# A change to a kernel

A Trainium2 kernel in Tile. Each change is traced through the code before it is run; then its result is given, and at the end why.

## The inputs

The reference program's inputs, by name, type and shape:

~~~text
L0_attn_x: float32 [16, 256, 128]
L0_attn_Wq: float32 [1024, 128]
L0_attn_Wk: float32 [256, 128]
L0_attn_Wv: float32 [256, 128]
L0_attn_Wo: float32 [128, 1024]
L0_attn_qA: float32 [8, 128]
L0_attn_qB: float32 [1024, 8]
L0_attn_kA: float32 [8, 128]
L0_attn_kB: float32 [256, 8]
L0_attn_vA: float32 [8, 128]
L0_attn_vB: float32 [256, 8]
L0_attn_oA: float32 [8, 1024]
L0_attn_oB: float32 [128, 8]
L0_ffn_router_w: float32 [8, 128]
L0_ffn_router_b: float32 [8]
L0_ffn_lang_w: float32 [4, 128]
L0_ffn_lang_b: float32 [4]
L0_ffn_w1: float32 [8, 128, 512]
L0_ffn_b1: float32 [8, 512]
L0_ffn_w2: float32 [8, 512, 128]
L0_ffn_b2: float32 [8, 128]
L1_attn_W_qkv: float32 [128, 384]
L1_attn_b_qkv: float32 [384]
L1_attn_W_out: float32 [128, 128]
L1_attn_b_out: float32 [128]
L1_ffn_gw: float32 [128, 32]
L1_ffn_gb: float32 [32]
L1_ffn_w1: float32 [32, 128, 64]
L1_ffn_b1: float32 [32, 64]
L1_ffn_w3: float32 [32, 128, 64]
L1_ffn_b3: float32 [32, 64]
L1_ffn_w2: float32 [32, 64, 128]
L1_ffn_b2: float32 [32, 128]
L1_ffn_sw1: float32 [128, 128]
L1_ffn_sb1: float32 [128]
L1_ffn_sw3: float32 [128, 128]
L1_ffn_sb3: float32 [128]
L1_ffn_sw2: float32 [128, 128]
L1_ffn_sb2: float32 [128]
~~~

## The kernel

This version passes the check below.

~~~python
import math
from contextlib import ExitStack
import concourse.bass as bass
import concourse.tile as tile
from concourse import mybir
from concourse.ap import dram_disjoint_views
from concourse._compat import with_exitstack
F32 = mybir.dt.float32
F32R = mybir.dt.float32r
BF16 = mybir.dt.bfloat16
I32 = mybir.dt.int32
U32 = mybir.dt.uint32
AF = mybir.ActivationFunctionType
ALU = mybir.AluOpType
AX = mybir.AxisListType
PSUM = bass.MemoryType.PSUM
DRAM = bass.MemoryType.DRAM
SP = mybir.EngineType.SP
P = 128
NB = 16
NT = 32
T = NT * P
D = 128
EPS = 1e-5
HQ, HKV, HD = 16, 4, 64
E0, K0, F0, SL0 = 8, 2, 512, 256
S0 = T * K0 // SL0 + E0
R0 = T + SL0
W0 = 2 * F0 + 4 + D
H1, D1 = 16, 8
E1, K1, F1, SL1 = 32, 4, 64, 128
S1 = T * K1 // SL1 + E1
R1 = T + SL1
W1 = 4 * F1 + 1
def bc(ap, shape):
    return ap.to_broadcast(shape)
class Plan:
    def __init__(self):
        self.acts = []
    def at(self, t, fn, *args):
        self.acts.append((t, len(self.acts), fn, args))
    def steps(self, t, dt, gen, n):
        for k in range(n - 1):
            self.at(t + k * dt, next, gen, None)
        self.at(t + (n - 1) * dt, lambda: list(gen))
    def run(self):
        for _, _, fn, args in sorted(self.acts, key=lambda z: z[:2]):
            fn(*args)
@with_exitstack
def mk_kernel(ctx, tc, a, out, stop=None):
    nc = tc.nc
    V, A, G, PE = nc.vector, nc.scalar, nc.gpsimd, nc.tensor
    const = ctx.enter_context(tc.tile_pool(name="const", bufs=1))
    ps = ctx.enter_context(tc.tile_pool(name="ps", bufs=6, space=PSUM))
    psa = ctx.enter_context(tc.tile_pool(name="psa", bufs=2, space=PSUM))
    class _Small:
        pool = None
        def tile(self, *args, **kw):
            return self.pool.tile(*args, **kw)
    small = _Small()
    def small_pool(c, name):
        small.pool = c.enter_context(tc.tile_pool(name=name, bufs=3))
    def bank(tag, shape):
        if tag == "av":
            t = psa.tile([P, 512], F32, tag="av", name="av")
        else:
            t = ps.tile([P, 512], F32, tag="b", name="b")
        n = 1
        for s in shape:
            n *= s
        v = t[:, :n]
        if len(shape) == 2:
            v = v.rearrange("p (a b) -> p a b", a=shape[0])
        elif len(shape) == 3:
            v = v.rearrange("p (a b c) -> p a b c", a=shape[0], b=shape[1])
        return v
    def load(name, shape, src, eng=None, dt=F32):
        t = const.tile(shape, dt, name=name, tag=name)
        (eng or nc.sync).dma_start(t, src)
        return t
    ident = load("ident", [P, P], a["c_ident"])
    x_sb = const.tile([P, NT, D], F32, name="x_sb")
    xin = a["x"].rearrange("(t p) d -> p t d", p=P)
    for c in range(8):
        nc.sync.dma_start(x_sb[:, 4 * c : 4 * c + 4, :], xin[:, 4 * c : 4 * c + 4, :])
    upper = const.tile([P, P], BF16, name="upper")
    ones = const.tile([P, P], BF16, name="ones")
    V.memset(ones, 1.0)
    half = const.tile([P, 8], F32, name="half")
    V.memset(half, -0.5)
    iota = load("iota", [P, 40], a["c_iota"])
    V.tensor_copy(upper, load("upf", [P, P], a["c_upper"]))
    zero = const.tile([P, SL0 // P * D], F32, name="zero")
    V.memset(zero, 0.0)
    def ln_stats(src):
        st = small.tile([P, 2, 6], F32, name="st")
        mv = small.tile([P, 2, 2], F32, name="mv")
        rs = small.tile([P, 2], F32, name="rs")
        for i in range(2):
            V.bn_stats(st[:, i, :], src[:, i, :])
            V.bn_aggr(mv[:, i, :], st[:, i, :])
        G.tensor_scalar(rs, mv[:, :, 1], EPS, None, ALU.add)
        G.tensor_tensor(rs, rs, half[:, 0:2], ALU.pow)
        return mv, rs
    def ln_apply(src, mv, rs, tag, pool):
        h = pool.tile([P, 2, D], F32, name=tag, tag=tag)
        for i in range(2):
            V.tensor_scalar(h[:, i, :], src[:, i, :], mv[:, i, 0:1], rs[:, i : i + 1],
                            ALU.subtract, ALU.mult)
        return h
    def transpose2(h, tag):
        pt = bank(tag, [2, P])
        for i in range(2):
            PE.transpose(pt[:, i, :], h[:, i, :], ident)
        return pt
    def split_T(h, pool, tag):
        pt = transpose2(h, "m")
        hi = pool.tile([P, 2, P], F32R, name=tag + "h", tag=tag + "h")
        lo = pool.tile([P, 2, P], F32R, name=tag + "l", tag=tag + "l")
        A.copy(hi, pt)
        V.tensor_tensor(lo, pt, hi.bitcast(F32), ALU.subtract)
        return hi, lo
    def split(pool, w, shape, name):
        hi = pool.tile(shape, F32R, name=name + "_h", tag=name + "_h")
        lo = pool.tile(shape, F32R, name=name + "_l", tag=name + "_l")
        A.copy(hi, w)
        V.tensor_tensor(lo, w, hi.bitcast(F32), ALU.subtract)
        return hi, lo
    def route_common(Ek, Kk, ix, carry, tabs, b, h, views, sfx):
        pos_all, posf_all, ixf_all = tabs
        ixf = ixf_all[:, 2 * b : 2 * b + 2, :]
        V.tensor_copy(ixf, ix[:, :, 0:Kk])
        oh = small.tile([P, 2, Kk, Ek], F32, name="oh" + sfx)
        for i in range(2):
            V.tensor_tensor(oh[:, i], bc(iota[:, None, 0:Ek], [P, Kk, Ek]),
                            bc(ixf[:, i, :, None], [P, Kk, Ek]), ALU.is_equal)
        mk = small.tile([P, 2, Ek], BF16, name="mk" + sfx)
        if Kk == 2:
            V.tensor_tensor(mk, oh[:, :, 0, :], oh[:, :, 1, :], ALU.add)
        else:
            with nc.allow_low_precision("0/1 counts are exact in bfloat16"):
                V.tensor_reduce(mk, oh.rearrange("p i k e -> p i e k"), AX.X, ALU.add)
        yield
        rk = bank("m", [3, Ek])
        PE.matmul(rk[:, 0, :], upper, mk[:, 0, :], start=True, stop=True)
        PE.matmul(rk[:, 1, :], upper, mk[:, 1, :], start=True, stop=False)
        PE.matmul(rk[:, 1, :], ones, mk[:, 0, :], start=False, stop=True)
        PE.matmul(rk[:, 2, :], ones, mk[:, 0, :], start=True, stop=False)
        PE.matmul(rk[:, 2, :], ones, mk[:, 1, :], start=False, stop=True)
        yield
        pf = small.tile([P, 2, Ek], F32, name="pf" + sfx)
        V.tensor_tensor(pf, rk[:, 0:2, :], bc(carry[:, None, :], [P, 2, Ek]), ALU.add)
        V.tensor_tensor(carry, rk[:, 2, :], carry, ALU.add)
        pm = small.tile([P, 2, Kk, Ek], F32, name="pm" + sfx)
        for i in range(2):
            V.tensor_tensor(pm[:, i], oh[:, i], bc(pf[:, i, None, :], [P, Kk, Ek]), ALU.mult)
        pr = posf_all[:, 2 * b : 2 * b + 2, :]
        V.tensor_reduce(pr, pm, AX.X, ALU.add)
        V.tensor_copy(pos_all[:, 2 * b : 2 * b + 2, :], pr)
        for i in range(2):
            for k in range(Kk):
                yield
                n = (2 * b + i) * Kk + k
                G.indirect_dma_start(
                    out=views[n],
                    out_offset=bass.IndirectOffsetOnAxis(
                        ap=pos_all[:, 2 * b + i, k : k + 1], axis=0),
                    in_=h[:, i, :], in_offset=None)
    def slot_table(Ek, Rk, SLk, Sk, carry, basev, views, nv0, sfx):
        sh = int(math.log2(SLk))
        ng = (Sk + P - 1) // P
        cur = small.tile([1, Ek], I32, name="cur" + sfx)
        V.tensor_copy(cur, carry[0:1, :])
        _, tails = nc.values_load_multi_w_load_instructions(
            cur[0:1, :], engines=[SP], min_val=0, max_val=Ek * Rk - SLk,
            skip_runtime_bounds_check_because="counts are at most the token count")
        for e, v in enumerate(tails):
            nc.sync.dma_start(
                views[nv0 + e][bass.ds(v, SLk), :].rearrange("(p i) d -> p (i d)", p=P),
                zero[:, : SLk // P * D])
        cnt = small.tile([P, Ek], F32, name="cnt" + sfx)
        V.tensor_tensor(cnt, carry, basev, ALU.subtract)
        V.tensor_scalar(cnt, cnt, float(SLk - 1), None, ALU.add)
        ci = small.tile([P, Ek], I32, name="ci" + sfx)
        V.tensor_copy(ci, cnt)
        V.tensor_scalar(ci, ci, sh, None, ALU.arith_shift_right)
        nt = small.tile([P, Ek], F32, name="nt" + sfx)
        V.tensor_copy(nt, ci)
        cum = small.tile([P, Ek], F32, name="cum" + sfx)
        one = small.tile([P, Ek], F32, name="one" + sfx)
        V.memset(one, 1.0)
        V.tensor_tensor_scan(cum, one, nt, 0.0, ALU.mult, ALU.add)
        dl = small.tile([P, Ek], F32, name="dl" + sfx)
        V.tensor_tensor(dl, cum, nt, ALU.subtract)
        V.scalar_tensor_tensor(dl, dl, float(SLk), basev, ALU.mult, ALU.subtract)
        tab = small.tile([P, ng, 2], F32, name="tab" + sfx)
        cmp = small.tile([P, ng, Ek], F32, name="cmp" + sfx)
        prod = small.tile([P, ng, Ek], F32, name="prod" + sfx)
        ev = small.tile([P, ng], F32, name="ev" + sfx)
        jv = small.tile([P, ng], F32, name="jv" + sfx)
        va = small.tile([P, ng], F32, name="va" + sfx)
        sv = iota[:, 32 : 32 + ng]
        for g in range(ng):
            V.tensor_scalar(cmp[:, g, :], cum, sv[:, g : g + 1], None, ALU.is_le)
        V.tensor_tensor(prod, cmp, bc(nt[:, None, :], [P, ng, Ek]), ALU.mult)
        V.tensor_reduce(ev, cmp, AX.X, ALU.add)
        V.tensor_reduce(jv, prod, AX.X, ALU.add)
        V.tensor_tensor(jv, sv, jv, ALU.subtract)
        V.tensor_scalar(va, ev, float(Ek), float(SLk), ALU.is_lt, ALU.mult)
        V.tensor_tensor(jv, jv, va, ALU.mult)
        V.scalar_tensor_tensor(tab[:, :, 0], ev, float(Rk), jv, ALU.mult, ALU.add)
        V.tensor_scalar(tab[:, :, 1], ev, float(Ek - 1), None, ALU.min)
        tp = bank("m", [ng, 128])
        for g in range(ng):
            PE.transpose(tp[0:2, g, :], tab[:, g, :], ident)
        ti = small.tile([2, ng * P], I32, name="ti" + sfx)
        V.tensor_copy(ti, tp[0:2].rearrange("p a b -> p (a b)"))
        t1 = small.tile([1, ng * P], I32, name="tr" + sfx)
        nc.sync.dma_start(t1, ti[1:2, :])
        return [ti[0:1, :], t1], dl
    def y_positions(Ek, Kk, tabs, dl, sfx):
        pos_all, posf_all, ixf_all = tabs
        CH = 256 // Ek
        for c in range(NT * Kk // CH):
            sl = lambda t: t.rearrange("p t k -> p (t k)")[:, c * CH : (c + 1) * CH]
            oh = small.tile([P, CH, Ek], F32, name="yo" + sfx)
            V.tensor_tensor(oh, bc(iota[:, None, 0:Ek], [P, CH, Ek]),
                            bc(sl(ixf_all)[:, :, None], [P, CH, Ek]), ALU.is_equal)
            V.tensor_tensor(oh, oh, bc(dl[:, None, :], [P, CH, Ek]), ALU.mult)
            ad = small.tile([P, CH], F32, name="ya" + sfx)
            V.tensor_reduce(ad, oh, AX.X, ALU.add)
            V.tensor_tensor(sl(pos_all), sl(posf_all), ad, ALU.add)
    def slot_regs(rows, s, n, lim):
        vals = []
        for r, t in enumerate(rows):
            _, v = nc.values_load_multi_w_load_instructions(
                t[0:1, s : s + n], engines=[SP], min_val=0, max_val=lim[r],
                skip_runtime_bounds_check_because="slot tables are bounded by construction")
            vals.append(v)
        return vals
    xb0 = nc.dram_tensor("xb0", [E0 * R0 + SL0, D], F32, kind="Internal").ap()
    yb0 = nc.dram_tensor("yb0", [S0 * SL0, D], F32, kind="Internal").ap()
    xv0 = dram_disjoint_views(xb0, NT * K0 + E0 + 1)
    base0 = load("base0", [P, E0], a["c_base0"])
    carry0 = load("carry0", [P, E0], a["c_base0"])
    pos0 = const.tile([P, NT, K0], I32, name="pos0")
    posf0 = const.tile([P, NT, K0], F32, name="posf0")
    ixf0 = const.tile([P, NT, K0], F32, name="ixf0")
    tabs0 = (pos0, posf0, ixf0)
    wgt0 = const.tile([P, NT, K0], F32, name="wgt0")
    nc.sync.dma_start(
        xv0[NT * K0 + E0][E0 * R0 : E0 * R0 + SL0, :].rearrange("(p i) d -> p (i d)", p=P), zero)
    with ExitStack() as c0:
        wp = c0.enter_context(tc.tile_pool(name="w0", bufs=1))
        wqh = wp.tile([P, HQ * HD], F32R, name="wqh")
        wql = wp.tile([P, HQ * HD], F32R, name="wql")
        wkvh = wp.tile([P, 512], F32R, name="wkvh")
        wkvl = wp.tile([P, 512], F32R, name="wkvl")
        wo = wp.tile([P, 8, D], F32, name="wo")
        with tc.tile_pool(name="prep", bufs=1) as pp:
            def lt(name, shape, src):
                t = pp.tile(shape, F32, name=name, tag=name)
                nc.sync.dma_start(t, src)
                return t
            wq = lt("wq", [P, 1024], a["wqT"])
            wkv = lt("wkv", [P, 512], a["wkvT"])
            wo_in = lt("wo_in", [P, 8, D], a["woT"])
            qa = lt("qa", [8, P], a["qA"])
            ka = lt("ka", [8, P], a["kA"])
            va_ = lt("va_", [8, P], a["vA"])
            oa = lt("oa", [8, 1024], a["oA"])
            qb = lt("qb", [8, 1024], a["qBT"])
            kb = lt("kb", [8, 256], a["kBT"])
            vb = lt("vb", [8, 256], a["vBT"])
            ob = lt("ob", [8, P], a["oBT"])
            for c in range(2):
                lp = bank("m", [512])
                PE.matmul(lp, qa, qb[:, c * 512 : (c + 1) * 512], start=True, stop=True)
                sl = wq[:, c * 512 : (c + 1) * 512]
                V.scalar_tensor_tensor(sl, lp, 2.0, sl, ALU.mult, ALU.add)
            lp = bank("m", [512])
            PE.matmul(lp[:, 0:256], ka, kb, start=True, stop=True)
            PE.matmul(lp[:, 256:512], va_, vb, start=True, stop=True)
            V.scalar_tensor_tensor(wkv, lp, 2.0, wkv, ALU.mult, ALU.add)
            for c in range(2):
                lp = bank("m", [4, P])
                for j in range(4):
                    jj = 4 * c + j
                    PE.matmul(lp[:, j, :], oa[:, jj * P : (jj + 1) * P], ob, start=True, stop=True)
                V.scalar_tensor_tensor(wo[:, 4 * c : 4 * c + 4, :], lp, 2.0,
                                       wo_in[:, 4 * c : 4 * c + 4, :], ALU.mult, ALU.add)
            A.copy(wqh, wq)
            V.tensor_tensor(wql, wq, wqh.bitcast(F32), ALU.subtract)
            A.copy(wkvh, wkv)
            V.tensor_tensor(wkvl, wkv, wkvh.bitcast(F32), ALU.subtract)
        wk = c0.enter_context(tc.tile_pool(name="wk0", bufs=2))
        w3 = c0.enter_context(tc.tile_pool(name="wk03", bufs=3))
        small_pool(c0, "sm0")
        def ld(name, shape, src):
            t = wp.tile(shape, F32, name=name, tag=name)
            nc.sync.dma_start(t, src)
            return t
        cq = ld("cq", [P, 2, HD], a["c_cq"])
        sq = ld("sq", [P, 2, HD], a["c_sq"])
        ck = ld("ck", [P, 2, HD], a["c_ck"])
        sk = ld("sk", [P, 2, HD], a["c_sk"])
        rw = ld("rw", [P, 12], a["rw"])
        rb = ld("rb", [P, 12], a["rb"])
        rdd = [nc.dram_tensor(f"rdd{i}", [4, 256], F32, kind="Internal").ap() for i in range(4)]
        pl = Plan()
        def rope(src, nh, ct, st, i, key):
            t1 = wk.tile([P, nh, HD], F32, name="t1", tag="t1" + key)
            t2 = wk.tile([P, nh, HD], F32, name="t2", tag="t2" + key)
            V.tensor_tensor(t1, src, bc(ct[:, i, None, :], [P, nh, HD]), ALU.mult)
            V.tensor_tensor(t2[:, :, 0:32], src[:, :, 32:64],
                            bc(st[:, i, None, 0:32], [P, nh, 32]), ALU.mult)
            V.tensor_tensor(t2[:, :, 32:64], src[:, :, 0:32],
                            bc(st[:, i, None, 32:64], [P, nh, 32]), ALU.mult)
            return t1, t2
        def proj(hi, lo, i, wh, wl, c0_, n):
            pq = bank("m", [n])
            cs = slice(c0_, c0_ + n)
            PE.matmul(pq, hi[:, i, :], wh[:, cs], start=True, stop=False)
            PE.matmul(pq, lo[:, i, :], wh[:, cs], start=False, stop=False)
            PE.matmul(pq, hi[:, i, :], wl[:, cs], start=False, stop=True)
            return pq
        def plan_qkv(b):
            t0 = HQ * b
            r = {}
            xb = x_sb[:, 2 * b : 2 * b + 2, :]
            def stats():
                r["mv"], r["rs"] = ln_stats(xb)
            def norm():
                r["h"] = ln_apply(xb, r["mv"], r["rs"], "h", wk)
            def tr():
                r["hi"], r["lo"] = split_T(r["h"], wk, "hT")
                r["V"] = w3.tile([P, 2, 256], F32, name="VT", tag="VT")
            pl.at(t0 - 18.6, stats)
            pl.at(t0 - 17.6, norm)
            pl.at(t0 - 17.1, tr)
            def kv(i):
                pk = proj(r["hi"], r["lo"], i, wkvh, wkvl, 0, 512)
                A.copy(r["V"][:, i, :], pk[:, 256:512])
                r["kt", i] = rope(pk[:, 0:256].rearrange("p (h d) -> p h d", h=HKV),
                                  HKV, ck, sk, i, "k")
            def kadd(i):
                t1, t2 = r["kt", i]
                G.tensor_tensor(t1, t1, t2, ALU.add)
                kh = wk.tile([P, HKV, 2, HD], F32, name="kh", tag="kh")
                r["k", 0, i] = kh
            def khi(i):
                kb_ = bc(r["kt", i][0][:, :, None, :], [P, HKV, 2, HD])
                A.copy(r["k", 0, i].bitcast(F32R), kb_)
            def klo(i):
                kb_ = bc(r["kt", i][0][:, :, None, :], [P, HKV, 2, HD])
                kl = wk.tile([P, HKV, 2, HD], F32, name="kl", tag="kl")
                G.tensor_tensor(kl, kb_, r["k", 0, i], ALU.subtract)
                r["k", 1, i] = kl
            def ktr(w, c):
                if c == 0:
                    nm_ = "KL" if w else "KH"
                    r[nm_] = wk.tile([P, HKV, 256], F32R, name=nm_, tag=nm_)
                dst = r["KL"] if w else r["KH"]
                pt = bank("m", [2, 2, P])
                for hh in range(2):
                    for i in range(2):
                        PE.transpose(pt[:, hh, i, :], r["k", w, i][:, 2 * c + hh, :, :]
                                     .rearrange("p a b -> p (a b)"), ident)
                A.copy(dst[:, 2 * c : 2 * c + 2, :], pt.rearrange("p a b c -> p a (b c)"))
            for i in range(2):
                t = t0 - 15.6 + i
                pl.at(t, kv, i)
                pl.at(t + 0.8, kadd, i)
                pl.at(t + 1.7, khi, i)
                pl.at(t + 2.2, klo, i)
            for n, (w, c) in enumerate(((0, 0), (0, 1), (1, 0), (1, 1))):
                pl.at(t0 - 11.1 + n, ktr, w, c)
            def q(c, i):
                pq = proj(r["hi"], r["lo"], i, wqh, wql, c * 512, 512)
                r["qt", i] = rope(pq.rearrange("p (h d) -> p h d", h=8), 8, cq, sq, i, f"q{i}")
                r["q", i] = wk.tile([P, 8, 2, HD], F32, name="qs", tag=f"qs{i}")
            def qadd(c, i):
                t1, t2 = r["qt", i]
                G.tensor_tensor(r["q", i][:, :, 0, :].bitcast(F32R), t1, t2, ALU.add)
            def qsub(c, i):
                t1, t2 = r["qt", i]
                G.tensor_tensor(t1, t1, r["q", i][:, :, 0, :], ALU.subtract)
            def qlo(c, i):
                t1, t2 = r["qt", i]
                G.tensor_tensor(r["q", i][:, :, 1, :], t1, t2, ALU.add)
            def qtr(c, d):
                if c == 0 and d == 0:
                    r["T1"] = wk.tile([P, HQ, 256], F32R, name="T1", tag="T1")
                pt = bank("m", [2, 2, P])
                for hh in range(2):
                    for i in range(2):
                        PE.transpose(pt[:, hh, i, :], r["q", i][:, 2 * d + hh, :, :]
                                     .rearrange("p a b -> p (a b)"), ident)
                h0 = 8 * c + 2 * d
                A.copy(r["T1"][:, h0 : h0 + 2, :], pt.rearrange("p a b c -> p a (b c)"))
            for c, tq in ((0, -13.6), (1, -7.6)):
                for i in range(2):
                    t = t0 + tq + i
                    pl.at(t, q, c, i)
                    pl.at(t + 0.8, qadd, c, i)
                    pl.at(t + 1.5, qsub, c, i)
                    pl.at(t + 2.2, qlo, c, i)
                for d in range(4):
                    pl.at(t0 + tq + 4.0 + 0.5 * d, qtr, c, d)
            return r
        def plan_heads(b, r):
            t0 = HQ * b
            def sc(h):
                if h == 0:
                    r["ao"] = wk.tile([P, 8, 256], F32, name="ao", tag="ao")
                g = h // 4
                if h % 4 == 0:
                    r["den", g] = small.tile([P, 2, 4], F32, name="den")
                sp = bank("s", [2, 256])
                for i in range(2):
                    lh = r["T1"][:, h, i * P : (i + 1) * P]
                    PE.matmul(sp[:, i, :], lh, r["KH"][:, g, :], start=True, stop=False)
                    PE.matmul(sp[:, i, :], lh, r["KL"][:, g, :], start=False, stop=True)
                r["s", h] = sp
            def mx(h):
                nm = small.tile([P, 2], F32, name="nm")
                V.tensor_reduce(nm, r["s", h], AX.X, ALU.max, negate=True)
                r["nm", h] = nm
            def ex(h):
                pr = w3.tile([P, 2, 256], F32, name="pr", tag="pr")
                den = r["den", h // 4]
                for i in range(2):
                    A.activation(pr[:, i, :], r["s", h][:, i, :], AF.Exp,
                                 bias=r["nm", h][:, i : i + 1],
                                 accum_out=den[:, i, h % 4 : h % 4 + 1])
                r["p", h] = pr
            def trp(h):
                tp = bank("t", [2, 256])
                for kt in range(2):
                    for i in range(2):
                        PE.transpose(tp[:, kt, i * P : (i + 1) * P],
                                     r["p", h][:, i, kt * P : (kt + 1) * P], ident)
                r["tp", h] = tp
            def cp(h):
                pt = w3.tile([P, 2, 256], F32, name="pt", tag="pt", bufs=4)
                if h % 2 == 0:
                    V.tensor_copy(pt, r["tp", h])
                else:
                    A.copy(pt, r["tp", h])
                r["pt", h] = pt
            def avm(h):
                g, j = h // 4, (h % 4) // 2
                if j == 0:
                    r["av", g] = bank("av", [2, 256])
                for kt in range(2):
                    for e in range(2):
                        PE.matmul(r["av", g][64 * e : 64 * e + 64, j, :],
                                  r["V"][:, kt, g * HD : (g + 1) * HD],
                                  r["pt", h - 1 + e][:, kt, :], start=(kt == 0), stop=(kt == 1))
            def rcp(g):
                rd = small.tile([P, 2, 4], F32, name="rd")
                V.reciprocal(rd, r["den", g])
                r["rd", g] = rd
            def rtr(g):
                rt = bank("m", [256])
                for i in range(2):
                    PE.transpose(rt[0:4, i * P : (i + 1) * P], r["rd", g][:, i, :], ident)
                r4 = small.tile([4, 256], F32, name="r4")
                A.copy(r4, rt[0:4, :])
                dv = rdd[(b * HKV + g) % 4]
                nc.sync.dma_start(dv, r4)
                bcn = w3.tile([P, 2, 256], F32, name="bcn", tag="bcn")
                for s in range(2):
                    nc.sync.dma_start(bcn[64 * s : 64 * s + 64, :, :],
                                      bass.AP(dv.tensor, dv.offset + s * 256,
                                              [[0, 64], [512, 2], [1, 256]]))
                r["bcn", g] = bcn
            def nrm(g):
                V.tensor_tensor(r["ao"][:, 2 * g : 2 * g + 2, :], r["av", g], r["bcn", g],
                                ALU.mult)
            for h in range(HQ):
                n = t0 + h
                pl.at(n, sc, h)
                pl.at(n + 0.45, mx, h)
                pl.at(n + 0.9, ex, h)
                pl.at(n + 2.2, trp, h)
                pl.at(n + 2.5, cp, h)
                if h % 2 == 1:
                    pl.at(n + 3.7, avm, h)
            for g in range(HKV):
                n = t0 + 4 * g + 3
                pl.at(n + 1.6, rcp, g)
                pl.at(n + 2.3, rtr, g)
                pl.at(n + 6.0, nrm, g)
            def outp(i):
                if i == 0:
                    r["po"] = bank("m", [2, D])
                for j in range(8):
                    PE.matmul(r["po"][:, i, :], r["ao"][:, j, i * P : (i + 1) * P], wo[:, j, :],
                              start=(j == 0), stop=(j == 7))
            def res():
                xb = x_sb[:, 2 * b : 2 * b + 2, :]
                V.tensor_tensor(xb, r["po"], xb, ALU.add)
            pl.at(t0 + 21.6, outp, 0)
            pl.at(t0 + 22.1, outp, 1)
            pl.at(t0 + 22.6, res)
            pl.steps(t0 + 23.6, 0.8, route0(b), 12)
        def route0(b):
            xb = x_sb[:, 2 * b : 2 * b + 2, :]
            mv, rs = ln_stats(xb)
            yield
            h = ln_apply(xb, mv, rs, "h2", w3)
            yield
            pt = transpose2(h, "m")
            hT = wk.tile([P, 2, P], F32, name="h2T", tag="h2T")
            A.copy(hT, pt)
            yield
            lg = bank("m", [2, 12])
            for i in range(2):
                PE.matmul(lg[:, i, :], hT[:, i, :], rw, start=True, stop=True)
            L = small.tile([P, 2, 12], F32, name="L")
            V.tensor_tensor(L, lg, bc(rb[:, None, :], [P, 2, 12]), ALU.add)
            m4 = small.tile([P, 2], F32, name="m4")
            V.tensor_reduce(m4, L[:, :, 8:12], AX.X, ALU.max, negate=True)
            e4 = small.tile([P, 2, 4], F32, name="e4")
            V.tensor_tensor(e4, L[:, :, 8:12], bc(m4[:, :, None], [P, 2, 4]), ALU.add)
            yield
            A.activation(e4, e4, AF.Exp)
            yield
            s4 = small.tile([P, 2], F32, name="s4")
            V.tensor_reduce(s4, e4, AX.X, ALU.add)
            V.reciprocal(s4, s4)
            lp5 = small.tile([P, 2, 5], F32, name="lp5")
            V.memset(lp5[:, :, 4:5], 0.0)
            V.tensor_tensor(lp5[:, :, 0:4], e4, bc(s4[:, :, None], [P, 2, 4]), ALU.mult)
            ew = small.tile([P, 2, 4], F32, name="ew")
            V.tensor_tensor(ew, lp5[:, :, 0:4], lp5[:, :, 1:5], ALU.add)
            L2 = small.tile([P, 2, 8], F32, name="L2")
            for q in range(2):
                V.scalar_tensor_tensor(L2[:, :, 4 * q : 4 * q + 4], ew, 0.1,
                                       L[:, :, 4 * q : 4 * q + 4], ALU.mult, ALU.add)
            m8 = small.tile([P, 2], F32, name="m8")
            V.tensor_reduce(m8, L2, AX.X, ALU.max, negate=True)
            e8 = small.tile([P, 2, 8], F32, name="e8")
            V.tensor_tensor(e8, L2, bc(m8[:, :, None], [P, 2, 8]), ALU.add)
            yield
            A.activation(e8, e8, AF.Exp)
            yield
            s8 = small.tile([P, 2], F32, name="s8")
            V.tensor_reduce(s8, e8, AX.X, ALU.add)
            V.reciprocal(s8, s8)
            V.tensor_tensor(e8, e8, bc(s8[:, :, None], [P, 2, 8]), ALU.mult)
            v8 = small.tile([P, 2, 8], F32, name="v8")
            ix = small.tile([P, 2, 8], U32, name="ix")
            for i in range(2):
                V.max(v8[:, i, :], e8[:, i, :])
                V.max_index(ix[:, i, :], v8[:, i, :], e8[:, i, :])
            sw = small.tile([P, 2], F32, name="sw")
            V.tensor_tensor(sw, v8[:, :, 0], v8[:, :, 1], ALU.add)
            V.reciprocal(sw, sw)
            V.tensor_tensor(wgt0[:, 2 * b : 2 * b + 2, :], v8[:, :, 0:2],
                            bc(sw[:, :, None], [P, 2, 2]), ALU.mult)
            yield from route_common(E0, K0, ix, carry0, tabs0, b, h, xv0, "0")
        for b in range(NB):
            plan_heads(b, plan_qkv(b))
        with tc.manual_schedule():
            pl.run()
        if stop == "a0":
            nc.sync.dma_start(out.rearrange("(t p) d -> p t d", p=P), x_sb)
            return
    with ExitStack() as c0:
        small_pool(c0, "sm0b")
        rows0, dl0 = slot_table(E0, R0, SL0, S0, carry0, base0, xv0, NT * K0, "0")
        y_positions(E0, K0, tabs0, dl0, "0")
        wr = c0.enter_context(tc.tile_pool(name="wr0", bufs=3))
        wk = c0.enter_context(tc.tile_pool(name="f0", bufs=2))
        GRP = 8
        for s in range(S0):
            if s % GRP == 0:
                xr, er = slot_regs(rows0, s, GRP, (E0 * R0, E0 - 1))
            j = s % GRP
            xg = wr.tile([P, 2, D], F32, name="xg")
            nc.sync.dma_start(xg, xb0[bass.ds(xr[j], SL0), :].rearrange("(p i) d -> p i d", p=P))
            wt = wr.tile([P, W0], F32, name="wt")
            nc.sync.dma_start(wt, a["rec0"][bass.ds(er[j], 1), :, :].rearrange("a p f -> p (a f)"))
            w1h, w1l = split(wk, wt[:, 0:F0], [P, F0], "w1")
            hi, lo = split_T(xg, wk, "xT")
            hT = wk.tile([P, 4, 256], F32, name="hTT")
            for c in range(2):
                pu = bank("s", [2, 256])
                for m in range(2):
                    cs = slice((2 * c + m) * P, (2 * c + m + 1) * P)
                    PE.matmul(pu[:, m, :], w1h[:, cs], hi, start=True, stop=False)
                    PE.matmul(pu[:, m, :], w1h[:, cs], lo, start=False, stop=False)
                    PE.matmul(pu[:, m, :], w1l[:, cs], hi, start=False, stop=True)
                for m in range(2):
                    q = 2 * c + m
                    A.activation(hT[:, q, :], pu[:, m, :], AF.Gelu,
                                 bias=wt[:, 2 * F0 + q : 2 * F0 + q + 1])
            py = bank("t", [2, D])
            for i in range(2):
                for q in range(4):
                    PE.matmul(py[:, i, :], hT[:, q, i * P : (i + 1) * P],
                              wt[:, F0 + q * D : F0 + (q + 1) * D],
                              start=(q == 0), stop=(q == 3))
            yg = wr.tile([P, 2, D], F32, name="yg")
            V.tensor_tensor(yg, py, bc(wt[:, None, 2 * F0 + 4 : W0], [P, 2, D]), ALU.add)
            nc.sync.dma_start(
                yb0[s * SL0 : (s + 1) * SL0, :].rearrange("(p i) d -> p i d", p=P), yg)
    xb1 = nc.dram_tensor("xb1", [E1 * R1 + SL1, D], F32, kind="Internal").ap()
    yb1 = nc.dram_tensor("yb1", [S1 * SL1, D], F32, kind="Internal").ap()
    xv1 = dram_disjoint_views(xb1, NT * K1 + E1 + 1)
    base1 = load("base1", [P, E1], a["c_base1"])
    carry1 = load("carry1", [P, E1], a["c_base1"])
    pos1 = const.tile([P, NT, K1], I32, name="pos1")
    posf1 = const.tile([P, NT, K1], F32, name="posf1")
    ixf1 = const.tile([P, NT, K1], F32, name="ixf1")
    tabs1 = (pos1, posf1, ixf1)
    wgt1 = const.tile([P, NT, K1], F32, name="wgt1")
    const1 = ctx.enter_context(tc.tile_pool(name="const1", bufs=1))
    h4T = const1.tile([P, NB, 2, P], F32, name="h4T")
    nc.sync.dma_start(xv1[NT * K1 + E1][E1 * R1 : E1 * R1 + SL1, :], zero[:, 0:D])
    with ExitStack() as c1:
        wp = c1.enter_context(tc.tile_pool(name="w1", bufs=1))
        wk = c1.enter_context(tc.tile_pool(name="wk1", bufs=2))
        w3 = c1.enter_context(tc.tile_pool(name="wk13", bufs=3))
        small_pool(c1, "sm1")
        def ld(name, shape, src):
            t = wp.tile(shape, F32, name=name, tag=name)
            nc.sync.dma_start(t, src)
            return t
        wqkv = ld("wqkv", [P, 384], a["wqkv"])
        wqkh, wqkl = split(wp, wqkv, [P, 384], "wqkv")
        bq = ld("bq", [1, 384], a["bqkv"])
        bqh, bql = split(wp, bq, [1, 384], "bq")
        on1 = wp.tile([1, P], F32R, name="on1")
        V.memset(on1.bitcast(F32), 1.0)
        wout = ld("wout", [P, D], a["wout"])
        bout = ld("bout", [P, D], a["bout"])
        gw = ld("gw", [P, E1], a["gw"])
        gb = ld("gb", [P, E1], a["gb"])
        NBUF = 2
        QS, KS, VS = [], [], []
        for n in range(NBUF):
            for lst, nm_ in ((QS, "QS"), (KS, "KS"), (VS, "VS")):
                t = wp.tile([P, 2, H1, 32], F32, name=f"{nm_}{n}")
                V.memset(t, 0.0)
                lst.append(t)
            V.memset(KS[n][:, :, :, 0:1], 1.0)
            V.memset(KS[n][:, :, :, 25:26], 1.0)
            V.memset(VS[n][:, :, :, 8:9], 1.0)
        def stackT(src, tag):
            dst = wk.tile([P, 4, 256], F32R, name=tag, tag=tag)
            for c in range(2):
                pt = bank("m", [2, 2, P])
                for gg in range(2):
                    g = 2 * c + gg
                    for i in range(2):
                        PE.transpose(pt[:, gg, i, :], src[:, i, 4 * g : 4 * g + 4, :]
                                     .rearrange("p a b -> p (a b)"), ident)
                A.copy(dst[:, 2 * c : 2 * c + 2, :], pt.rearrange("p a b c -> p a (b c)"))
            return dst
        def l1_attn(b):
            qs, ks, vs = QS[b % NBUF], KS[b % NBUF], VS[b % NBUF]
            xb = x_sb[:, 2 * b : 2 * b + 2, :]
            for i in range(2):
                for k in range(K0):
                    yk = w3.tile([P, D], F32, name="yk", tag=f"yk{k}")
                    G.indirect_dma_start(
                        out=yk, out_offset=None, in_=yb0,
                        in_offset=bass.IndirectOffsetOnAxis(
                            ap=pos0[:, 2 * b + i, k : k + 1], axis=0))
                    V.scalar_tensor_tensor(xb[:, i, :], yk, wgt0[:, 2 * b + i, k : k + 1],
                                           xb[:, i, :], ALU.mult, ALU.add)
            mv, rs = ln_stats(xb)
            h = ln_apply(xb, mv, rs, "h3", wk)
            hi, lo = split_T(h, wk, "hT1")
            for i in range(2):
                pq = bank("m", [384])
                PE.matmul(pq, hi[:, i, :], wqkh, start=True, stop=False)
                PE.matmul(pq, lo[:, i, :], wqkh, start=False, stop=False)
                PE.matmul(pq, hi[:, i, :], wqkl, start=False, stop=False)
                PE.matmul(pq, on1, bqh, start=False, stop=False)
                PE.matmul(pq, on1, bql, start=False, stop=True)
                p3 = pq.rearrange("p (c h d) -> p c h d", c=3, h=H1)
                q, k, v = p3[:, 0], p3[:, 1], p3[:, 2]
                for o in (1, 17):
                    A.copy(qs[:, i, :, o : o + 8].bitcast(F32R), q)
                V.tensor_tensor(qs[:, i, :, 9:17], q, qs[:, i, :, 1:9], ALU.subtract)
                for o in (1, 9):
                    A.copy(ks[:, i, :, o : o + 8].bitcast(F32R), k)
                V.tensor_tensor(ks[:, i, :, 17:25], k, ks[:, i, :, 1:9], ALU.subtract)
                A.copy(vs[:, i, :, 0:8], v)
            kT = stackT(ks, "kT")
            qT = stackT(qs, "qT")
            nm = small.tile([P, 2, H1], F32, name="nm1")
            for h_ in range(H1):
                g, r = h_ // 4, 32 * (h_ % 4)
                sp = bank("s", [2, 256])
                for i in range(2):
                    PE.matmul(sp[:, i, :], qT[r : r + 32, g, i * P : (i + 1) * P],
                              kT[r : r + 32, g, :], start=True, stop=True,
                              tile_position=(r, 0))
                V.tensor_reduce(nm[:, :, h_], sp, AX.X, ALU.max, negate=True)
            V.tensor_copy(qs[:, :, :, 0].bitcast(F32R), nm)
            V.tensor_tensor(qs[:, :, :, 25], nm, qs[:, :, :, 0], ALU.subtract)
            qT2 = stackT(qs, "qT2")
            V.memset(qs[:, :, :, 0:1], 0.0)
            V.memset(qs[:, :, :, 25:26], 0.0)
            avs = wk.tile([P, 4, 256], F32, name="avs")
            for g in range(4):
                if g % 2 == 0:
                    av = bank("av", [2, 256])
                pts = []
                for j in range(4):
                    r = 32 * j
                    sp = bank("t", [2, 256])
                    for kt in range(2):
                        PE.matmul(sp[:, kt, :], kT[r : r + 32, g, kt * P : (kt + 1) * P],
                                  qT2[r : r + 32, g, :], start=True, stop=True,
                                  tile_position=(r, 0))
                    pt = w3.tile([P, 2, 256], F32, name="pt1", tag=f"pt{j}")
                    A.activation(pt, sp, AF.Exp)
                    pts.append(pt)
                for kt in range(2):
                    for j in range(4):
                        PE.matmul(av[32 * j : 32 * j + 32, g % 2, :], vs[:, kt, 4 * g + j, :],
                                  pts[j][:, kt, :], start=(kt == 0), stop=(kt == 1))
                if g % 2 == 1:
                    A.copy(avs[:, g - 1 : g + 1, :], av)
            o = wk.tile([P, 2, H1, D1], F32, name="o1")
            for i in range(2):
                pt = bank("m", [H1, 32])
                for g in range(4):
                    PE.transpose(pt[:, 4 * g : 4 * g + 4, :].rearrange("p a b -> p (a b)"),
                                 avs[:, g, i * P : (i + 1) * P], ident)
                rd = small.tile([P, H1], F32, name="rd1")
                V.reciprocal(rd, pt[:, :, 8])
                V.tensor_scalar(rd, rd, 1.0 / math.sqrt(D), None, ALU.mult)
                V.tensor_tensor(o[:, i], pt[:, :, 0:8], bc(rd[:, :, None], [P, H1, D1]), ALU.mult)
            pt = bank("m", [2, P])
            for i in range(2):
                PE.transpose(pt[:, i, :], o[:, i].rearrange("p a b -> p (a b)"), ident)
            oT = wk.tile([P, 2, P], F32, name="oT")
            A.copy(oT, pt)
            xo = wk.tile([P, 2, D], F32, name="xo")
            G.tensor_tensor(xo, xb, bc(bout[:, None, :], [P, 2, D]), ALU.add)
            po = bank("m", [2, D])
            for i in range(2):
                PE.matmul(po[:, i, :], oT[:, i, :], wout, start=True, stop=True)
            V.tensor_tensor(xb, po, xo, ALU.add)
        def route1(b):
            xb = x_sb[:, 2 * b : 2 * b + 2, :]
            mv, rs = ln_stats(xb)
            h = ln_apply(xb, mv, rs, "h4", w3)
            pt = transpose2(h, "m")
            hT = h4T[:, b]
            A.copy(hT, pt)
            lg = bank("m", [2, E1])
            for i in range(2):
                PE.matmul(lg[:, i, :], hT[:, i, :], gw, start=True, stop=True)
            L = small.tile([P, 2, E1], F32, name="L1")
            V.tensor_tensor(L, lg, bc(gb[:, None, :], [P, 2, E1]), ALU.add)
            m = small.tile([P, 2], F32, name="mm1")
            V.tensor_reduce(m, L, AX.X, ALU.max, negate=True)
            e = small.tile([P, 2, E1], F32, name="e1")
            V.tensor_tensor(e, L, bc(m[:, :, None], [P, 2, E1]), ALU.add)
            A.activation(e, e, AF.Exp)
            s = small.tile([P, 2], F32, name="s1")
            V.tensor_reduce(s, e, AX.X, ALU.add)
            V.reciprocal(s, s)
            sc = small.tile([P, 2, E1], F32, name="sc1")
            V.tensor_tensor(sc, e, bc(s[:, :, None], [P, 2, E1]), ALU.mult)
            s4 = sc.rearrange("p i (g c) -> p (i g) c", c=4)
            pa = small.tile([P, 16, 6], F32, name="pa1")
            V.tensor_tensor(pa[:, :, 0:2], s4[:, :, 0:2], s4[:, :, 2:4], ALU.add)
            V.tensor_tensor(pa[:, :, 2:5], s4[:, :, 0:3], s4[:, :, 1:4], ALU.add)
            V.tensor_tensor(pa[:, :, 5:6], s4[:, :, 0:1], s4[:, :, 3:4], ALU.add)
            gs = small.tile([P, 2, 8], F32, name="gs1")
            V.tensor_reduce(gs.rearrange("p i g -> p (i g)"), pa, AX.X, ALU.max)
            gv = small.tile([P, 2, 8], F32, name="gv1")
            gi = small.tile([P, 2, 8], U32, name="gi1")
            for i in range(2):
                V.max(gv[:, i, :], gs[:, i, :])
                V.max_index(gi[:, i, :], gv[:, i, :], gs[:, i, :])
            gf = small.tile([P, 2, 4], F32, name="gf1")
            V.tensor_copy(gf, gi[:, :, 0:4])
            gk = small.tile([P, 2, 8, 4], F32, name="gk1")
            for i in range(2):
                V.tensor_tensor(gk[:, i], bc(iota[:, 0:8, None], [P, 8, 4]),
                                bc(gf[:, i, None, :], [P, 8, 4]), ALU.is_equal)
            kp = small.tile([P, 2, 8], F32, name="kp1")
            V.tensor_reduce(kp, gk, AX.X, ALU.add)
            V.tensor_scalar(kp, kp, 2.0, -1.0, ALU.mult, ALU.add)
            ms = small.tile([P, 2, E1], F32, name="ms1")
            V.tensor_tensor(ms.rearrange("p i (g c) -> p (i g) c", c=4), s4,
                            bc(kp.rearrange("p i g -> p (i g)")[:, :, None], [P, 16, 4]), ALU.min)
            v8 = small.tile([P, 2, 8], F32, name="v81")
            ix = small.tile([P, 2, 8], U32, name="ix1")
            for i in range(2):
                V.max(v8[:, i, :], ms[:, i, :])
                V.max_index(ix[:, i, :], v8[:, i, :], ms[:, i, :])
            V.tensor_copy(wgt1[:, 2 * b : 2 * b + 2, :], v8[:, :, 0:4])
            list(route_common(E1, K1, ix, carry1, tabs1, b, h, xv1, "1"))
        for b in range(NB):
            l1_attn(b)
            route1(b)
        if stop == "a1":
            nc.sync.dma_start(out.rearrange("(t p) d -> p t d", p=P), x_sb)
            return
    with ExitStack() as c1:
        small_pool(c1, "sm1b")
        rows1, dl1 = slot_table(E1, R1, SL1, S1, carry1, base1, xv1, NT * K1, "1")
        y_positions(E1, K1, tabs1, dl1, "1")
        wp = c1.enter_context(tc.tile_pool(name="ws", bufs=1))
        wr = c1.enter_context(tc.tile_pool(name="wr1", bufs=4))
        wk = c1.enter_context(tc.tile_pool(name="f1", bufs=3))
        def ld(name, shape, src):
            t = wp.tile(shape, F32, name=name, tag=name)
            nc.sync.dma_start(t, src)
            return t
        sw1 = ld("sw1", [P, P], a["sw1"])
        sw3 = ld("sw3", [P, P], a["sw3"])
        sw2 = ld("sw2", [P, P], a["sw2"])
        sb1 = ld("sb1", [P, 1], a["sb1"])
        sb3 = ld("sb3", [P, 1], a["sb3"])
        sb2 = ld("sb2", [P, D], a["sb2"])
        NH = 4
        HH = []
        for n in range(NH):
            t = wp.tile([65, P], F32, name=f"HH{n}")
            V.memset(t, 1.0)
            HH.append(t)
        def shared(b):
            hT = h4T[:, b].rearrange("p a b -> p (a b)")
            pa = bank("s", [2, 256])
            PE.matmul(pa[:, 0, :], sw1, hT, start=True, stop=True)
            PE.matmul(pa[:, 1, :], sw3, hT, start=True, stop=True)
            s = wk.tile([P, 256], F32, name="ss")
            A.activation(s, pa[:, 0, :], AF.Silu, bias=sb1)
            gt = wk.tile([P, 256], F32, name="sg")
            V.scalar_tensor_tensor(gt, pa[:, 1, :], sb3, s, ALU.add, ALU.mult)
            xb = x_sb[:, 2 * b : 2 * b + 2, :]
            G.tensor_tensor(xb, xb, bc(sb2[:, None, :], [P, 2, D]), ALU.add)
            po = bank("t", [2, D])
            for i in range(2):
                PE.matmul(po[:, i, :], gt[:, i * P : (i + 1) * P], sw2, start=True, stop=True)
            V.tensor_tensor(xb, po, xb, ALU.add)
        for b in range(NB):
            shared(b)
        GRP = 8
        for s in range(S1):
            if s % GRP == 0:
                xr, er = slot_regs(rows1, s, GRP, (E1 * R1, E1 - 1))
            j = s % GRP
            xg = wr.tile([P, D], F32, name="xg1")
            nc.sync.dma_start(xg, xb1[bass.ds(xr[j], SL1), :])
            wt = wr.tile([P, W1], F32, name="wt1")
            nc.sync.dma_start(wt, a["rec1"][bass.ds(er[j], 1), :, :].rearrange("a p f -> p (a f)"))
            px = bank("m", [P])
            PE.transpose(px, xg, ident)
            xT = wk.tile([P, P], F32, name="xT1")
            A.copy(xT, px)
            pu = bank("s", [P])
            PE.matmul(pu, wt[:, 0:P], xT, start=True, stop=True)
            sl = wk.tile([P, P], F32, name="sl")
            A.activation(sl[64:128, :], pu[0:64, :], AF.Silu, bias=wt[0:64, 256:257])
            hh = HH[s % NH]
            V.scalar_tensor_tensor(hh[0:64, :], pu[64:128, :], wt[64:128, 256:257], sl[64:128, :],
                                   ALU.add, ALU.mult)
            py = bank("t", [D])
            PE.matmul(py, hh, wt[0:65, P : 2 * P], start=True, stop=True)
            yg = wr.tile([P, D], F32, name="yg1")
            V.tensor_copy(yg, py)
            nc.sync.dma_start(yb1[s * SL1 : (s + 1) * SL1, :], yg)
        ov = out.rearrange("(t p) d -> p t d", p=P)
        for t in range(NT):
            for k in range(K1):
                yk = wr.tile([P, D], F32, name="yk1", tag=f"yk1{k}")
                G.indirect_dma_start(
                    out=yk, out_offset=None, in_=yb1,
                    in_offset=bass.IndirectOffsetOnAxis(ap=pos1[:, t, k : k + 1], axis=0))
                V.scalar_tensor_tensor(x_sb[:, t, :], yk, wgt1[:, t, k : k + 1], x_sb[:, t, :],
                                       ALU.mult, ALU.add)
            if t % 4 == 3:
                nc.sync.dma_start(ov[:, t - 3 : t + 1, :], x_sb[:, t - 3 : t + 1, :])
def _layout(inp):
    import numpy as np
    f = lambda n: np.asarray(inp[n])
    c = np.ascontiguousarray
    d = {}
    perm = np.concatenate([np.arange(0, HD, 2), np.arange(1, HD, 2)])
    pq = (np.arange(HQ)[:, None] * HD + perm[None, :]).reshape(-1)
    pk = (np.arange(HKV)[:, None] * HD + perm[None, :]).reshape(-1)
    d["x"] = f("L0_attn_x").reshape(T, D)
    d["wqT"] = f("L0_attn_Wq")[pq].T
    d["wkvT"] = np.concatenate([f("L0_attn_Wk")[pk], f("L0_attn_Wv")], 0).T
    d["woT"] = f("L0_attn_Wo").T.reshape(8, P, D).transpose(1, 0, 2)
    for n in "qkvo":
        d[n + "A"] = f(f"L0_attn_{n}A")
    d["qBT"] = f("L0_attn_qB")[pq].T
    d["kBT"] = f("L0_attn_kB")[pk].T
    d["vBT"] = f("L0_attn_vB").T
    d["oBT"] = f("L0_attn_oB").T
    d["rw"] = np.concatenate([f("L0_ffn_router_w"), f("L0_ffn_lang_w")], 0).T
    rep = lambda v: np.broadcast_to(v, (P,) + v.shape)
    d["rb"] = rep(np.concatenate([f("L0_ffn_router_b"), f("L0_ffn_lang_b")]))
    d["rec0"] = np.concatenate(
        [f("L0_ffn_w1"),
         f("L0_ffn_w2").reshape(E0, 4, P, D).transpose(0, 2, 1, 3).reshape(E0, P, 4 * D),
         f("L0_ffn_b1").reshape(E0, 4, P).transpose(0, 2, 1),
         np.broadcast_to(f("L0_ffn_b2")[:, None, :], (E0, P, D))], 2)
    d["wqkv"] = f("L1_attn_W_qkv")
    d["bqkv"] = f("L1_attn_b_qkv")[None, :]
    d["wout"] = f("L1_attn_W_out")
    d["bout"] = rep(f("L1_attn_b_out"))
    d["gw"] = f("L1_ffn_gw")
    d["gb"] = rep(f("L1_ffn_gb"))
    w2 = f("L1_ffn_w2")
    w2p = np.zeros((E1, P, D), w2.dtype)
    w2p[:, :F1] = w2
    w2p[:, F1] = f("L1_ffn_b2")
    d["rec1"] = np.concatenate(
        [f("L1_ffn_w1"), f("L1_ffn_w3"), w2p,
         np.concatenate([f("L1_ffn_b1"), f("L1_ffn_b3")], 1)[:, :, None]], 2)
    d["sw1"], d["sw3"], d["sw2"] = f("L1_ffn_sw1"), f("L1_ffn_sw3"), f("L1_ffn_sw2")
    d["sb1"], d["sb3"] = f("L1_ffn_sb1")[:, None], f("L1_ffn_sb3")[:, None]
    d["sb2"] = rep(f("L1_ffn_sb2"))
    f32 = np.float32
    inv = f32(1.0) / np.power(f32(10000.0), np.arange(0, HD, 2, dtype=f32) / f32(HD)).astype(f32)
    fr = (np.arange(256, dtype=f32)[:, None] * inv[None, :]).astype(f32)
    cos, sin = np.cos(fr).astype(f32), np.sin(fr).astype(f32)
    ct = np.concatenate([cos, cos], 1).reshape(2, P, HD).transpose(1, 0, 2)
    st = np.concatenate([-sin, sin], 1).reshape(2, P, HD).transpose(1, 0, 2)
    d["c_ck"], d["c_sk"] = ct, st
    d["c_cq"], d["c_sq"] = ct * f32(0.125), st * f32(0.125)
    d["c_ident"] = np.eye(P, dtype=f32)
    d["c_upper"] = np.triu(np.ones((P, P), f32), 1)
    io = np.zeros((P, 40), f32)
    io[:, :32] = np.arange(32)
    for g in range(8):
        io[:, 32 + g] = np.arange(P) + g * P
    d["c_iota"] = io
    d["c_base0"] = rep((np.arange(E0) * R0).astype(f32))
    d["c_base1"] = rep((np.arange(E1) * R1).astype(f32))
    return {k: c(v) for k, v in d.items()}
def kernel(**inputs):
    import concourse.bacc as _bacc
    import concourse.tile as _tile
    from concourse.bass_utils import run_bass_kernel_spmd as _run
    d = _layout(inputs)
    nc = _bacc.Bacc("TRN2", target_bir_lowering=False, num_devices=1)
    arrays, aps = {}, {}
    for n, v in d.items():
        arrays[f"in_{n}_dram"] = v
        aps[n] = nc.dram_tensor(f"in_{n}_dram", v.shape, mybir.dt.from_np(v.dtype),
                                kind="ExternalInput").ap()
    out = nc.dram_tensor("out_0_dram", (T, D), F32, kind="ExternalOutput").ap()
    with _tile.TileContext(nc) as tc:
        mk_kernel(tc, aps, out)
    r = _run(nc, [arrays], core_ids=[0])
    return r.results[0]["out_0_dram"].reshape(NB, 256, D)
~~~

## The check

Each version is built for the chip and then run in the instruction-level simulator with its race detector on. The run must end, and the outputs must be finite and agree with the reference within bounds. A version can fail by a data race, a semaphore race, a deadlock, NaN or inf, wrong values, a read of memory that it has not written, or a refusal by the build. The simulator fills memory that was never written with NaN and refuses most reads of bytes that still belong to an earlier tile. Tile gives a tile its slot at its first write; tiles of one tag take their slots in the order in which the code first writes them, while other ready work may be reordered; a deadlock over slots is found when the kernel is built.

## Change 1, to the kernel above

~~~diff
--- before.py
+++ after.py
@@ -335,9 +335,9 @@
             def tr():
                 r["hi"], r["lo"] = split_T(r["h"], wk, "hT")
                 r["V"] = w3.tile([P, 2, 256], F32, name="VT", tag="VT")
-            pl.at(t0 - 18.6, stats)
-            pl.at(t0 - 17.6, norm)
-            pl.at(t0 - 17.1, tr)
+            pl.at(t0 - 19.6, stats)
+            pl.at(t0 - 18.2, norm)
+            pl.at(t0 - 17.6, tr)
             def kv(i):
                 pk = proj(r["hi"], r["lo"], i, wkvh, wkvl, 0, 512)
                 A.copy(r["V"][:, i, :], pk[:, 256:512])
@@ -368,7 +368,7 @@
                                      .rearrange("p a b -> p (a b)"), ident)
                 A.copy(dst[:, 2 * c : 2 * c + 2, :], pt.rearrange("p a b c -> p a (b c)"))
             for i in range(2):
-                t = t0 - 15.6 + i
+                t = t0 - 16.4 + i * 0.7
                 pl.at(t, kv, i)
                 pl.at(t + 0.8, kadd, i)
                 pl.at(t + 1.7, khi, i)
@@ -377,28 +377,28 @@
                 pl.at(t0 - 11.1 + n, ktr, w, c)
             def q(c, i):
                 pq = proj(r["hi"], r["lo"], i, wqh, wql, c * 512, 512)
-                r["qt", i] = rope(pq.rearrange("p (h d) -> p h d", h=8), 8, cq, sq, i, f"q{i}")
-                r["q", i] = wk.tile([P, 8, 2, HD], F32, name="qs", tag=f"qs{i}")
+                r["qt", c, i] = rope(pq.rearrange("p (h d) -> p h d", h=8), 8, cq, sq, i, f"q{i}")
+                r["q", c, i] = wk.tile([P, 8, 2, HD], F32, name="qs", tag=f"qs{i}")
             def qadd(c, i):
-                t1, t2 = r["qt", i]
-                G.tensor_tensor(r["q", i][:, :, 0, :].bitcast(F32R), t1, t2, ALU.add)
+                t1, t2 = r["qt", c, i]
+                G.tensor_tensor(r["q", c, i][:, :, 0, :].bitcast(F32R), t1, t2, ALU.add)
             def qsub(c, i):
-                t1, t2 = r["qt", i]
-                G.tensor_tensor(t1, t1, r["q", i][:, :, 0, :], ALU.subtract)
+                t1, t2 = r["qt", c, i]
+                G.tensor_tensor(t1, t1, r["q", c, i][:, :, 0, :], ALU.subtract)
             def qlo(c, i):
-                t1, t2 = r["qt", i]
-                G.tensor_tensor(r["q", i][:, :, 1, :], t1, t2, ALU.add)
+                t1, t2 = r["qt", c, i]
+                G.tensor_tensor(r["q", c, i][:, :, 1, :], t1, t2, ALU.add)
             def qtr(c, d):
                 if c == 0 and d == 0:
                     r["T1"] = wk.tile([P, HQ, 256], F32R, name="T1", tag="T1")
                 pt = bank("m", [2, 2, P])
                 for hh in range(2):
                     for i in range(2):
-                        PE.transpose(pt[:, hh, i, :], r["q", i][:, 2 * d + hh, :, :]
+                        PE.transpose(pt[:, hh, i, :], r["q", c, i][:, 2 * d + hh, :, :]
                                      .rearrange("p a b -> p (a b)"), ident)
                 h0 = 8 * c + 2 * d
                 A.copy(r["T1"][:, h0 : h0 + 2, :], pt.rearrange("p a b c -> p a (b c)"))
-            for c, tq in ((0, -13.6), (1, -7.6)):
+            for c, tq in ((0, -14.6), (1, -8.6)):
                 for i in range(2):
                     t = t0 + tq + i
                     pl.at(t, q, c, i)
@@ -406,7 +406,7 @@
                     pl.at(t + 1.5, qsub, c, i)
                     pl.at(t + 2.2, qlo, c, i)
                 for d in range(4):
-                    pl.at(t0 + tq + 4.0 + 0.5 * d, qtr, c, d)
+                    pl.at(t0 + tq + 5.5 + 0.7 * d, qtr, c, d)
             return r
         def plan_heads(b, r):
             t0 = HQ * b
~~~

### Trace

1. Hunks in order.
 - `stats` moves from t0-18.6 to t0-19.6, `norm` from -17.6 to -18.2, `tr` from -17.1 to -17.6. Touched: small tags `st`, `mv`, `rs`; `wk` tags `h`, `hTh`, `hTl`; one PSUM bank of tag `b`.
 - The `kv`/`kadd`/`khi`/`klo` chain starts at -16.4 and its second trip is 0.7 later instead of 1. Tags `t1k`, `t2k`, `kh`, `kl`, `VT`, one bank each.
 - Keys `r["qt", i]` and `r["q", i]` become `r["qt", c, i]` and `r["q", c, i]`. Tags and shapes are unchanged.
 - `q` starts at -14.6 and -8.6 instead of -13.6 and -7.6. `qtr` goes from offset 4.0 with step 0.5 to 5.5 with step 0.7.

2. New times relative to t0 = 16b. `kv` -16.4, -15.7; `kadd` -15.6, -14.9; `khi` -14.7, -14.0; `klo` -14.2, -13.5; `ktr` -11.1, -10.1, -9.1, -8.1 (unmoved). For c=0: `q` -14.6, -13.6; `qadd` -13.8, -12.8; `qsub` -13.1, -12.1; `qlo` -12.4, -11.4; `qtr` -9.1, -8.4, -7.7, -7.0. For c=1: `q` -8.6, -7.6; `qadd` -7.8, -6.8; `qsub` -7.1, -6.1; `qlo` -6.4, -5.4; `qtr` -3.1, -2.4, -1.7, -1.0. `run` sorts by time, so this is the order in which the code writes the instructions.

3. Does each value exist before its reader? `stats` (-19.6) precedes `norm` (-18.2), which precedes `tr` (-17.6), which sets `r["hi"]`, `r["lo"]` and `r["V"]` before `kv` at -16.4. Per i, `kv`, `kadd`, `khi`, `klo` keep their order. The last `klo` (-13.5) precedes `ktr(1, 0)` at -9.1. The last `khi` (-14.0) precedes `ktr(0, 0)` at -11.1. `qlo(0, 1)` at -11.4 precedes the first `qtr` at -9.1, and `qlo(1, 1)` at -5.4 precedes -3.1. Every `T1` slice is written by -1.0, before `sc(0)` at 0.

4. Is the overlap of c=0 and c=1 safe? `q(1, 0)` at -8.6 now runs before `qtr(0, 1..3)` at -8.4, -7.7, -7.0, and `q(1, 1)` at -7.6 before `qtr(0, 3)`. With the old key `qtr(0, 1..3)` would have picked up the c=1 tile for i=0, and `qtr(0, 3)` for i=1 as well. The new line `r["q", c, i][:, 2 * d + hh, :, :]` picks the c=0 tile. All five q functions carry c, and no printed line still uses the two-part keys for these; `r["q", c, i]` cannot collide with `r["k", w, i]`. The names hold.

5. Are there slots enough for that overlap? Tag `qs0` lies in `wk` with 2 bufs. In block b, c=0 takes one slot (first write `qadd` -13.8, last read `qtr` -7.0); c=1 takes the other (first write -7.8, last read -1.0). Its previous occupant, block b-1's c=1 tile, was last read at -17.0. The next block's c=0 writes at +2.2, long after -7.0. Two live at once is the most. `t1q0`/`t2q0` live from `q` to `qlo`: -14.6 to -12.4, then -8.6 to -6.4, so no pressure.

6. Other multi-buffered tiles, by lifetime.
 - `hTh`/`hTl`: -17.6 to `q(1, 1)` at -7.6, 10 units, against 32 for two slots.
 - `VT`, 3 slots: first write -16.4, last read `avm(15)` at 18.7. Block b+3 first writes at 48-16.4 = 31.6.
 - `T1`: -9.1 to 15; block b+2 writes at 22.9.
 - `KH`: -11.1 to 15; block b+2 writes at 20.9.
 - `kh`, `kl`: two per block, read out by -8.1; the next block writes after +0.4.
 No first write precedes the last read of the tile whose slot it takes.

7. Could `st`/`mv`/`rs`, 3 bufs and shared with `route0`, be recycled early? Modulo 16 the qkv pair is at 12.4 and 13.8, and `route0`'s `ln_stats` and `ln_apply` are at 7.6 and 8.4. The intervals are disjoint, so one set at a time is live.

8. PSUM: `ps` has 6 slots under the one tag `b`. A seventh allocation written while all six slots are still held can block for ever under a fixed order, if the readers that would free a slot come behind it. Tiles held across plan steps are `sp` (n to n+0.9), `tp` (n+2.2 to n+2.5), `po` (21.6 to 22.6) and `rk` (one `route0` step). Times modulo 16 of allocations in the steady state:
 - `sc` at each integer, `trp` at each integer + 0.2;
 - `rtr` 5.3, 9.3, 13.3, 1.3;
 - `ktr` 4.9, 5.9, 6.9, 7.9;
 - `kv` 15.6, 0.3;
 - `tr` 14.4;
 - `q` 1.4, 2.4, 7.4, 8.4;
 - `qtr` 6.9, 7.6, 8.3, 9.0, 12.9, 13.6, 14.3, 15.0;
 - `route0` transpose 9.2, `lg` 10.0, `rk` 14.0;
 - `po` 5.6.

9. The crowded windows, counting allocations made after the held tile and before its release.
 - `sp` at 7 to 7.9: `trp` 7.2, `q` 7.4, `qtr` 7.6, perhaps `ktr` 7.9 on the tie: 4.
 - `sp` at 9 to 9.9: `qtr` 9.0, `trp` and transpose 9.2, `rtr` 9.3: 4.
 - `sp` at 14 to 14.9: `rk`, `trp` 14.2, `qtr` 14.3, `tr` 14.4: 4.
 - `rk` 14.0 to 14.8: at most `sc`, `trp`, `qtr`, `tr`: 4.
 - `po` 5.6 to 6.6: `ktr` 5.9, `sc` 6.0, `trp` 6.2: 3.
 - `sp` at 6: `trp`, with `ktr` and `qtr` at the 6.9 tie: at most 3.
 - `sp` at 8: `trp`, `qtr`, `q`: 3.
 Five would still fit beside the held tile, so slots never wait on a later reader. Rounding at a tie is already counted in.

10. First and last trips. Block 0 starts at -19.6, when `x_sb` needs only its load; Tile orders that read after the DMA. Block 15 has no following qkv, so there is less pressure. `res` writes only its own two token tiles of `x_sb`, and `stats(b)` reads only block b's, so the earlier `stats` reads nothing altered by another block.

11. Operands: engines, dtypes and shapes are those already present, with no GpSimd access to PSUM (`qadd` reads SBUF `t1`, `t2`). The Trainium skill's PSUM page warns that bank sharing by two engines at once is an error; Tile serializes same-bank pairs, and no hand-written semaphore is involved. Space: no tag or shape grew.

12. Weighing. The riskiest new access is `qtr(0, 1..3)` after `q(1, 0)`; `r["q", c, i]` with two `qs` slots closes it. The PSUM counts peak at five of six. No fault was found, so the forecast is a pass, with the remaining doubt on slot behaviour in the retimed order.

Verdict before the run: it passes the check (chance of passing: 92 in 100).

### Result

The version passed the check.

## Why change 1 passed

A near version produced NaN or inf:

~~~text
NonfiniteError: b_292 has 32768 nan elements, 50%
~~~

From that version to this one:

~~~diff
--- before.py
+++ after.py
@@ -378,15 +378,15 @@
             def q(c, i):
                 pq = proj(r["hi"], r["lo"], i, wqh, wql, c * 512, 512)
-                r["qt", i] = rope(pq.rearrange("p (h d) -> p h d", h=8), 8, cq, sq, i, f"q{i}")
-                r["q", i] = wk.tile([P, 8, 2, HD], F32, name="qs", tag=f"qs{i}")
+                r["qt", c, i] = rope(pq.rearrange("p (h d) -> p h d", h=8), 8, cq, sq, i, f"q{i}")
+                r["q", c, i] = wk.tile([P, 8, 2, HD], F32, name="qs", tag=f"qs{i}")
             def qadd(c, i):
-                t1, t2 = r["qt", i]
-                G.tensor_tensor(r["q", i][:, :, 0, :].bitcast(F32R), t1, t2, ALU.add)
+                t1, t2 = r["qt", c, i]
+                G.tensor_tensor(r["q", c, i][:, :, 0, :].bitcast(F32R), t1, t2, ALU.add)
             def qsub(c, i):
-                t1, t2 = r["qt", i]
-                G.tensor_tensor(t1, t1, r["q", i][:, :, 0, :], ALU.subtract)
+                t1, t2 = r["qt", c, i]
+                G.tensor_tensor(t1, t1, r["q", c, i][:, :, 0, :], ALU.subtract)
             def qlo(c, i):
-                t1, t2 = r["qt", i]
-                G.tensor_tensor(r["q", i][:, :, 1, :], t1, t2, ALU.add)
+                t1, t2 = r["qt", c, i]
+                G.tensor_tensor(r["q", c, i][:, :, 1, :], t1, t2, ALU.add)
             def qtr(c, d):
                 if c == 0 and d == 0:
@@ -395,5 +395,5 @@
                 for hh in range(2):
                     for i in range(2):
-                        PE.transpose(pt[:, hh, i, :], r["q", i][:, 2 * d + hh, :, :]
+                        PE.transpose(pt[:, hh, i, :], r["q", c, i][:, 2 * d + hh, :, :]
                                      .rearrange("p a b -> p (a b)"), ident)
                 h0 = 8 * c + 2 * d
~~~

The place most easily broken is the overlap of the two q halves. `q(1, 0)` at t0-8.6 now runs before `qtr(0, 1)` at -8.4, `qtr(0, 2)` at -7.7 and `qtr(0, 3)` at -7.0.

The dictionary lookup in `qtr` happens when the plan step runs, so a key without c returns whichever tile was stored last. `r["q", c, i][:, 2 * d + hh, :, :]` returns the c=0 tile. The two slots of tag `qs0` keep that tile alive until -7.0, while c=1 is first written by `qadd(1, 0)` at -7.8.

The near version has `r["q", i]`. At -8.4 its key for i=0 already names the c=1 tile, which nothing has written. For i=1 it still names c=0, because `q(1, 1)` comes at -7.6. One bank view `[2, 2, P]` holds 128 × 512 = 65536 elements, and i=0 fills 2 × 128 columns on 128 partitions: 32768, exactly the 50% of the message. The name `b_292` fits tag `b`. That it is `qtr(0, 1)` of block 0 is likely; the message does not name the instruction.

The deciding rule comes from the code and the message: for `qtr` to transpose q's values, the tile must be written, under the name that is read, before the read; in the near version it was not, and memory that was never written is filled with NaN.

On a chip. No chip run of this version is shown, and a pass in the simulator leaves that open.

The trace in hindsight. The forecast was right. Step 4 decided it: "the new line" with c in its key picks the c=0 tile, and step 5 adds that two `qs0` slots suffice. The near version's run bears out step 4's account of the old key. The `sp` window at 5 to 5.9, not listed in step 9, also has four later allocations, so the peak of five banks stands. The pass settles the doubt about slot behaviour in the retimed order, as far as the simulator goes. No step rested on left-out lines.

To carry over. When retimed plan steps let a second half start before the first half's last reader, check that every dictionary key that the second half sets anew while the first half still reads it carries the half's index, and that the tag has a slot for each half alive at once.
